# A change to a kernel

A Trainium2 kernel in raw Bass. Each change is traced through the code before it is run; then its result is given, and at the end why.

## The inputs

The reference program's inputs, by name, type and shape:

~~~text
L0_attn_x: float32 [8, 256, 128]
L0_attn_Wz: float32 [128, 128]
L0_attn_bz: float32 [128]
L0_attn_Wh: float32 [128, 128]
L0_attn_bh: float32 [128]
L0_ffn_Wqkv: float32 [6, 128, 3072]
L0_ffn_q_scale: float32 [6, 64]
L0_ffn_k_scale: float32 [6, 64]
L0_ffn_Wo: float32 [6, 1024, 128]
L0_ffn_ln_g: float32 [6, 128]
L0_ffn_ln_b: float32 [6, 128]
L0_ffn_W1: float32 [6, 128, 682]
L0_ffn_b1: float32 [6, 682]
L0_ffn_W2: float32 [6, 341, 128]
L0_ffn_b2: float32 [6, 128]
L1_attn_Wqa: float32 [128, 64]
L1_attn_Wqb: float32 [64, 128]
L1_attn_Wkva: float32 [128, 32]
L1_attn_Wkvb: float32 [32, 64]
L1_attn_Wout: float32 [128, 128]
L1_attn_bout: float32 [128]
L1_ffn_W1: float32 [8, 128, 512]
L1_ffn_b1: float32 [8, 512]
L1_ffn_W2: float32 [8, 512, 128]
L1_ffn_b2: float32 [8, 128]
L1_ffn_Wg: float32 [128, 8]
L1_ffn_bg: float32 [8]
~~~

## The kernel

This version passes the check below. Parts that the changes do not touch are left out, as marked.

~~~python
import math
from contextlib import ExitStack
import numpy as np
import concourse.bass as bass
from concourse import mybir
from concourse.bass import ds
F32 = mybir.dt.float32
BF16 = mybir.dt.bfloat16
I32 = mybir.dt.int32
U32 = mybir.dt.uint32
ALU = mybir.AluOpType
ACT = mybir.ActivationFunctionType
AX = mybir.AxisListType
P = 128
D = 128
NB, SEQ = 8, 256
NT = SEQ // P
DEPTH = 6
HEADS, DH = 16, 64
INNER = HEADS * DH
WIN = 32
NWT = P // WIN
NW = SEQ // WIN
HH = HEADS // 2
HP = HH // 2
UPB = NT * 2
FF = int(D * 4 * 2 / 3)
FC = math.ceil(FF / P)
FSZ = [min(P, FF - P * c) for c in range(FC)]
QH, KVH, QL, KVL, QD = 16, 4, 64, 32, 8
GRP = QH // KVH
NE, DFF = 8, 512
EC = DFF // P
TILES = NB * NT
TG = 4
NGR = TILES // TG
GW = TG * P
EPS = 1e-5
NEG = -1e30
MAGIC = float(0x5F3759DF)
NR_STEPS = 11
WL_STEPS = NR_STEPS + 3
LN_STEPS = NR_STEPS + 4
CONST_COLS = {}
# ... lines 45 to 49 left out
CONST_N = _at
class Signal:
    def __init__(self, sem, per=1, credit=0):
        self.sem, self.per, self.credit = sem, per, credit
    def after(self, n, k=None):
        return (n + self.credit) * self.per + (self.per if k is None else k) if self.per > 1 else n + self.credit + 1
    def start(self, eng):
        if self.credit:
            eng.sem_inc(self.sem, self.credit * self.per)
def steps(eng, count, lag):
    for s in range(lag):
        yield s, (lambda d, s=s: s >= d)
    with eng.Fori(lag, count) as s:
        yield s, (lambda d: True)
    for s in range(count, count + lag):
        yield s, (lambda d, s=s: s - d < count)
def mixed_kernel(nc, A, out):
    with ExitStack() as ctx:
        def sb(name, shape, dt=F32):
            return ctx.enter_context(nc.sbuf_tensor(name, shape, dt))
        def sig(name, per=1, credit=0):
            return Signal(ctx.enter_context(nc.semaphore(name)), per, credit)
        bank = [ctx.enter_context(nc.psum_tensor(f"bank{i}", [P, 512], F32)) for i in range(8)]
        const = sb("const", [P, CONST_N])
        def cst(name):
            a, b = CONST_COLS[name]
            return const[:, a:b]
# ... lines 77 to 94 left out
        xnF = sb("xnF", [P, NB * SEQ])
# ... lines 96 to 102 left out
        xs = sb("xs", [P, SEQ])
        sq = sb("sq", [P, HEADS, DH])
# ... lines 105 to 126 left out
        w1 = sb("w1", [P, 2 * FF])
        w2 = sb("w2", [P, FC, D])
        lngb = sb("lngb", [P, 2])
        b1c = sb("b1c", [P, 2, FC])
        b2c = sb("b2c", [P, 1])
        gs = sb("gs", [P, FC, SEQ])
# ... lines 133 to 141 left out
        ZK = GRP * P // 32
# ... lines 143 to 149 left out
        NTB = len(cpT)
# ... lines 151 to 187 left out
        ln_out = sig("ln_out", credit=1)
# ... lines 189 to 194 left out
        xs_in = sig("xs_in")
        q_mm, k_mm, v_mm = (sig(x, credit=1) for x in ("q_mm", "k_mm", "v_mm"))
# ... lines 197 to 199 left out
        q_sq, k_sq, v_ev = (sig(x, credit=2) for x in ("q_sq", "k_sq", "v_ev"))
        qt_ev, kt_ev, p_exp, pt_ev, ot_ev = (sig(x, credit=4) for x in ("qt_ev", "kt_ev", "p_exp", "pt_ev", "ot_ev"))
        q_mul, k_mul = sig("q_mul", credit=2), sig("k_mul", credit=2)
# ... lines 203 to 209 left out
        ld_wf = sig("ld_wf")
        h_mm, f_mm = sig("h_mm", per=FC, credit=2), sig("f_mm", credit=3)
        g_act, h_mul = sig("g_act", per=FC, credit=1), sig("h_mul", per=FC, credit=2)
        f_res = sig("f_res", credit=NB)
# ... lines 214 to 227 left out
        TAIL_LOADS = 9 + KVH
# ... lines 229 to 239 left out
        LA_LOADS, LF_LOADS = 8, 10
        LN_F, LN_C = 0, DEPTH * NB
        def hold(eng):
            eng.sem_inc(held.sem, 1)
        def col(t, a):
            return t[:, a:a + 1]
        def wide_turn(pe, w, g, src, bank_):
            for t in range(TG):
                mm = pe.transpose(bank_[:, t * P:(t + 1) * P], src(g * TG + t), ident)
            mm.then_inc(w_turn.sem, 1)
        def wide_stats(dve, tok, g):
            for t in range(g * TG, (g + 1) * TG):
                ins = dve.bn_stats(wst[:, t, :], tok[:, t, :])
            return ins
        def wide_normalise(dve, w, tok):
            dve.wait_ge(w_chain.sem, w_chain.after(w, 1))
            for t in range(TILES):
                ins = dve.bn_aggr(wmv[:, t, :], wst[:, t, :])
            ins.then_inc(w_chain.sem, 1)
            dve.wait_ge(w_chain.sem, w_chain.after(w, 2))
            dve.tensor_scalar(wve[:, :], wmv[:, :, 1], EPS, None, ALU.add).then_inc(w_chain.sem, 1)
            rsqrt(dve, wy[:, :], wve[:, :], wt[:, :], w_chain, w, 3)
            dve.wait_ge(w_chain.sem, w_chain.after(w))
            for g in range(NGR):
                for t in range(g * TG, (g + 1) * TG):
                    ins = dve.tensor_scalar(wnorm[:, t, :], tok[:, t, :], wmv[:, t, 0:1], wy[:, t:t + 1], ALU.subtract, ALU.mult)
                ins.then_inc(w_norm.sem, 1)
        def wide_back(pe, w, g, bank_):
            pe.wait_ge(w_norm.sem, w_norm.after(NGR * w + g))
            for t in range(TG):
                mm = pe.transpose(bank_[:, t * P:(t + 1) * P], wnorm[:, g * TG + t, :], ident)
            mm.then_inc(w_back.sem, 1)
        def wide_out(act, w, g, bank_, dst):
            act.wait_ge(w_back.sem, w_back.after(NGR * w + g))
            act.activation(dst[:, g * GW:(g + 1) * GW], bank_[:, :], ACT.Copy).then_inc(w_out.sem, 1)
        def ln_turn_in(pe, i, src, dst):
            pe.wait_ge(ln_in.sem, ln_in.after(i))
            pe.wait_ge(ln_tok.sem, ln_tok.after(i - 1))
            for t in range(NT):
                mm = pe.transpose(dst[:, t * P:(t + 1) * P], src[:, t * P:(t + 1) * P], ident)
            mm.then_inc(ln_t1.sem, 1)
        def ln_keep(act, i, src):
            act.wait_ge(ln_t1.sem, ln_t1.after(i))
            act.wait_ge(ln_stats.sem, ln_stats.after(i - 1))
            act.activation(lnk[:, :, :].rearrange("p t d -> p (t d)"), src, ACT.Copy).then_inc(ln_tok.sem, 1)
        def ln_turn_out(pe, i, dst):
            pe.wait_ge(ln_stats.sem, ln_stats.after(i))
            pe.wait_ge(ln_out.sem, ln_out.after(i - 1))
            for t in range(NT):
                mm = pe.transpose(dst[:, t * P:(t + 1) * P], lnx[:, t, :], ident)
            mm.then_inc(ln_t2.sem, 1)
# ... lines 291 to 305 left out
        def ln_normalise(dve, i, lo=0, hi=LN_STEPS):
            for k in range(lo, hi):
# ... lines 308 to 318 left out
                elif k == 2:
                    dve.wait_ge(ln_chain.sem, ln_chain.after(i, 2))
                    dve.tensor_scalar(lnve[:, :], lnmv[:, :, 1], EPS, None, ALU.add).then_inc(ln_chain.sem, 1)
                elif k < 3 + NR_STEPS:
                    rsqrt(dve, lny[:, :], lnve[:, :], lnt[:, :], ln_chain, i, 3, k - 3, k - 2)
                else:
# ... lines 325 to 329 left out
                    ins.then_inc(ln_stats.sem, 1)
        def seq_cols(b, n=SEQ, off=0):
            return ds(b * SEQ + off, n) if not isinstance(b, int) else slice(b * SEQ + off, b * SEQ + off + n)
        def shifted_copy(dve, dst, b):
            h = D // 2
            dve.tensor_copy(dst[0:h, :], uT[0:h, seq_cols(b)])
            return dve.tensor_copy(dst[h:D, 1:SEQ], uT[h:D, seq_cols(b, SEQ - 1)])
        L_T, L_S, L_P, L_O = 1, 2, 3, 4
        L_N = UPB + 1
        def units(eng, layer):
            for bs, live in steps(eng, NB, 2):
                B = layer * NB + bs
                n0 = B * UPB
                for j in range(UPB):
                    yield bs, B, j, (lambda d, j=j, live=live: live((d - j + UPB - 1) // UPB)), (lambda d, n0=n0, j=j: n0 + j - d)
        def attention_pe(pe, layer):
            for bs, B, j, live, unit in units(pe, layer):
                if live(0):
                    n, h, t = unit(0), j // NT, j % NT
                    if j == 0:
                        pe.wait_ge(xs_in.sem, xs_in.after(layer * (NB + 1) + bs))
                    xt = xs[:, t * P:(t + 1) * P]
                    pe.wait_ge(q_sq.sem, q_sq.after(n - 1))
                    pe.matmul(bank[0][:, :], xt, wqkv[:, h * 512:(h + 1) * 512], start=True, stop=True).then_inc(q_mm.sem, 1)
                    pe.wait_ge(k_mul.sem, k_mul.after(n - 1))
                    pe.matmul(bank[1][:, :], xt, wqkv[:, INNER + h * 512:INNER + (h + 1) * 512],
                              start=True, stop=True).then_inc(k_mm.sem, 1)
                if live(L_N + j) and j in (1, 3):
                    i = LN_F + B - 2
# ... lines 359 to 384 left out
                if live(0):
# ... lines 386 to 388 left out
                    if j == 0:
                        if isinstance(bs, int) and bs == 0:
                            pe.wait_ge(f_res.sem, f_res.after(B - 1))
                    if j in (1, 3) and live(L_N + j):
                        read, i = (ln_tok if j == 1 else ln_out), LN_F + B - 2
                        pe.wait_ge(read.sem, read.after(i))
                    pe.matmul(bank[2][:, :], xt, wqkv[:, 2 * INNER + h * 512:2 * INNER + (h + 1) * 512],
                              start=True, stop=True).then_inc(v_mm.sem, 1)
                if live(L_S):
                    n = unit(L_S)
# ... lines 399 to 442 left out
                    pe.wait_ge(v_ev.sem, v_ev.after(unit(0) if live(0) else n))
                    pe.wait_ge(u_res.sem, u_res.after(n - 1))
                    if j in (1, 3) and live(L_N + j) and not live(0):
                        read, i = (ln_tok if j == 1 else ln_out), LN_F + B - 2
                        pe.wait_ge(read.sem, read.after(i))
                    for c in range(HP):
                        mm = pe.matmul(bank[2][:, 0:P], wo[:, h * HP + c, :], attT[:, h * HP + c, t * P:(t + 1) * P],
                                       start=(c == 0), stop=(c == HP - 1))
                    mm.then_inc(y_mm.sem, 1)
        def attention_act(act, layer):
            for bs, B, j, live, unit in units(act, layer):
                if live(0):
                    n = unit(0)
                    act.wait_ge(k_mm.sem, k_mm.after(n))
                    act.wait_ge(sq_half.sem, sq_half.after(n - 1))
                    act.activation(sq[:, HH:, :], bank[1][:, :].rearrange("p (h d) -> p h d", d=DH), ACT.Square).then_inc(k_sq.sem, 1)
                    act.wait_ge(q_mul.sem, q_mul.after(n))
                    act.activation(sq[:, 0:HH, :], bank[0][:, :].rearrange("p (h d) -> p h d", d=DH), ACT.Square).then_inc(q_sq.sem, 1)
                if live(L_N + j) and j == 1:
                    ln_keep(act, LN_F + B - 2, bank[2][:, 0:SEQ])
                if live(L_N + j) and j == 3:
                    act.wait_ge(ln_t2.sem, ln_t2.after(LN_F + B - 2))
                    act.wait_ge(ld_wf.sem, (layer + 1) * 16 * LF_LOADS)
                    act.activation(xnF[:, seq_cols(bs - 2)], bank[2][:, 0:SEQ], ACT.Identity, bias=lngb[:, 1:2],
                                   scale=lngb[:, 0:1]).then_inc(ln_out.sem, 1)
                if live(0):
                    act.wait_ge(v_mm.sem, v_mm.after(n))
                    act.wait_ge(v_dma[j].sem, v_dma[j].after(B - 1))
                    act.activation(vS[:, j, :, :, :].rearrange("p e q d -> p q e d"),
                                   bank[2][:, :].rearrange("p (q e d) -> p q e d", e=2, d=DH), ACT.Copy).then_inc(v_ev.sem, 1)
                if live(L_P):
                    n = unit(L_P)
                    act.wait_ge(pt_mm.sem, pt_mm.after(n))
                    act.wait_ge(o_mm.sem, o_mm.after(n - 1))
                    act.activation(pT[:, :, :].rearrange("p a b -> p (a b)"), bank[6][:, :], ACT.Copy).then_inc(pt_ev.sem, 1)
                if live(L_O):
                    n = unit(L_O)
                    jj = (j - L_O) % UPB
                    h, t = jj // NT, jj % NT
                    act.wait_ge(ot_mm.sem, ot_mm.after(n))
                    act.activation(attT[:, h * HP:(h + 1) * HP, t * P:(t + 1) * P],
                                   bank[4][:, :].rearrange("p (a b) -> p a b", a=HP), ACT.Copy).then_inc(ot_ev.sem, 1)
                if live(L_S):
                    n = unit(L_S)
                    par = (j - L_S) % 2
                    act.wait_ge(s_nb.sem, s_nb.after(n))
                    act.wait_ge(pt_mm.sem, pt_mm.after(n - 2))
                    act.wait_ge(p_sum.sem, p_sum.after(n - 2))
                    for hd in range(HH):
                        ins = act.activation(pr[:, par, hd, :], bank[5][:, hd * 64:(hd + 1) * 64], ACT.Exp,
                                             scale=sc8[:, (j - L_S) % UPB, hd:hd + 1], bias=nbias[:, par, hd:hd + 1])
                    ins.then_inc(p_exp.sem, 1)
                if live(L_T):
                    n = unit(L_T)
                    jj = (j - L_T) % UPB
                    h, t = jj // NT, jj % NT
                    act.wait_ge(qt_mm.sem, qt_mm.after(n))
                    act.activation(qT[:, :, :].rearrange("p a b -> p (a b)"), bank[3][:, :], ACT.Copy).then_inc(qt_ev.sem, 1)
                    act.wait_ge(kt_mm.sem, kt_mm.after(n))
                    for e in range(2):
                        ins = act.activation(kBD[64 * e:64 * e + 64, h, :, e, WIN + t * P:WIN + (t + 1) * P],
                                             bank[4][64 * e:64 * e + 64, :].rearrange("p (a b) -> p a b", a=HP), ACT.Copy)
                    ins.then_inc(kt_ev.sem, 1)
        def attention_dve(dve, layer):
            dve.wait_ge(tabs.sem, layer + 1)
            for bs, B, j, live, unit in units(dve, layer):
                if j == 0 and isinstance(bs, int) and bs == 0:
                    dve.wait_ge(f_res.sem, f_res.after(B - 1))
                    dve.wait_ge(v_mm.sem, v_mm.after(unit(0) - 1))
                    shifted_copy(dve, xs, 0).then_inc(xs_in.sem, 1)
                def factors(lag, lo, hi):
                    if live(lag):
                        if lo == 0:
                            n = unit(lag)
                            dve.wait_ge(ss_red.sem, ss_red.after(n, 2))
                            dve.wait_ge(k_norm.sem, k_norm.after(n - 1))
                            dve.wait_ge(sc_done.sem, sc_done.after(n - 1))
                        rsqrt(dve, rn[:, :], ss[:, :], rnt[:, :], nr_chain, unit(lag), 0, lo, hi)
                def norm(at, lo, hi):
                    if j == at and live(L_N + j):
                        ln_normalise(dve, LN_F + B - 2, lo, hi)
                t = j % NT
                for m, (mm, mul, add) in enumerate(((q_mm, q_mul, q_add), (k_sq, k_mul, k_add))):
                    if live(0):
# ... lines 527 to 530 left out
                        dve.wait_ge(mm.sem, mm.after(n))
                        dve.wait_ge(add.sem, add.after(n - 1))
                        dve.tensor_tensor(t1[:, m], src, tab[:, 0, :].unsqueeze(1).broadcast_to([P, HH, DH]), ALU.mult)
                    factors(L_T, 4 + 2 * m, 5 + 2 * m)
                    if live(0):
                        dve.tensor_tensor(t2[:, m].rearrange("p h (s d) -> p h s d", s=2), swp,
                                          tab[:, 1, :].rearrange("p (s d) -> p s d", s=2).unsqueeze(1).broadcast_to([P, HH, 2, DH // 2]),
                                          ALU.mult).then_inc(mul.sem, 1)
                    factors(L_T, 5 + 2 * m, 6 + 2 * m)
                if live(L_P):
                    n, par = unit(L_P), (j - L_P) % 2
                    dve.wait_ge(p_exp.sem, p_exp.after(n))
                    dve.tensor_reduce(psm[:, par, :], pr[:, par], AX.X, ALU.add).then_inc(p_sum.sem, 1)
                norm(2, 6, 7)
                factors(L_T, 8, 9)
# ... lines 546 to 551 left out
                if live(L_S):
                    n, par = unit(L_S), (j - L_S) % 2
                    dve.wait_ge(s_mm.sem, s_mm.after(n))
                    dve.tensor_reduce(mx[:, par, :], bank[5][:, :].rearrange("p (h k) -> p h k", h=HH), AX.X, ALU.max).then_inc(s_max.sem, 1)
                if live(L_S):
                    dve.wait_ge(s_max.sem, s_max.after(n))
                    dve.wait_ge(sc_done.sem, sc_done.after(n))
                    dve.wait_ge(p_exp.sem, p_exp.after(n - 2))
                    dve.scalar_tensor_tensor(out=nbias[:, par, :], in0=mx[:, par, :], scalar=-1.0,
                                             in1=sc8[:, (j - L_S) % UPB, :], op0=ALU.mult, op1=ALU.mult).then_inc(s_nb.sem, 1)
                norm(2, 8, 9)
                if live(L_T):
                    n, jj = unit(L_T), (j - L_T) % UPB
                    dve.wait_ge(nr_chain.sem, nr_chain.after(n))
                    dve.wait_ge(p_exp.sem, p_exp.after(n - UPB))
                    dve.tensor_scalar(sc8[:, jj, :], rn[:, 0:HH], 8.0, None, ALU.mult).then_inc(sc_done.sem, 1)
                norm(2, 9, 10)
                if live(0):
                    n = unit(0)
                    dve.wait_ge(sq_half.sem, sq_half.after(n))
                    dve.wait_ge(nr_chain.sem, nr_chain.after(n - 1))
                    dve.tensor_reduce(ss[:, :], sqh[:, :, :], AX.X, ALU.add).then_inc(ss_red.sem, 1)
                norm(1, 0, 1)
                if j == UPB - 1 and live(0):
                    dve.wait_ge(v_mm.sem, v_mm.after(unit(0)))
                    shifted_copy(dve, xs, bs + 1).then_inc(xs_in.sem, 1)
                if live(0):
                    dve.wait_ge(ss_red.sem, ss_red.after(n, 1))
# ... lines 580 to 582 left out
                if live(L_P):
# ... lines 584 to 587 left out
                    dve.tensor_tensor(ob[:, par], bank[7][:, :].rearrange("p (h d) -> p h d", h=HH),
                                      rinv[:, par, :].unsqueeze(2).broadcast_to([P, HH, DH]), ALU.mult).then_inc(o_norm.sem, 1)
                norm(1, 2, 3)
                norm(2, 11, 12)
# ... lines 592 to 596 left out
                if j == 0 and live(L_N + j):
                    dve.wait_ge(u_res.sem, u_res.after(unit(L_N)))
                    dve.wait_ge(ln_t1.sem, ln_t1.after(LN_F + B - 3))
                    shifted_copy(dve, lns, bs - 2).then_inc(ln_in.sem, 1)
                if live(L_O):
                    n = unit(L_O)
                    u = uT[:, seq_cols(bs if j >= L_O else bs - 1, P, (j - L_O) % NT * P)]
                    dve.wait_ge(y_mm.sem, y_mm.after(n))
                    dve.wait_ge(u_res.sem, u_res.after(n - NT))
                    dve.tensor_tensor(u, u, bank[2][:, 0:P], ALU.add).then_inc(u_res.sem, 1)
        def attention_pool(pool, layer):
            pool.wait_ge(ld_wa.sem, (layer + 1) * 16 * LA_LOADS)
            pool.wait_ge(k_mul.sem, k_mul.after(layer * NB * UPB - 1))
            for t in range(NT):
                ins = pool.tensor_tensor(rot[:, t], rot_base[:, t], qks[:, :, :], ALU.mult)
            ins.then_inc(tabs.sem, 1)
            for bs, B, j, live, unit in units(pool, layer):
                if live(0):
                    n, par = unit(0), j % 2
                    pool.wait_ge(q_mul.sem, q_mul.after(n))
                    pool.wait_ge(qt_mm.sem, qt_mm.after(n - 2))
                    pool.tensor_tensor(qr[:, par, :].rearrange("p (h d) -> p h d", h=HH), t1[:, 0], t2[:, 0], ALU.add).then_inc(q_add.sem, 1)
                    pool.wait_ge(k_sq.sem, k_sq.after(n))
                    pool.wait_ge(q_sq.sem, q_sq.after(n))
                    pool.wait_ge(ss_red.sem, ss_red.after(n - 1, 1))
                    pool.tensor_tensor(sqh[:, :, :], sq[:, :, 0:DH // 2], sq[:, :, DH // 2:], ALU.add).then_inc(sq_half.sem, 1)
                if live(L_T):
                    n, par = unit(L_T), (j - L_T) % 2
                    pool.wait_ge(k_add.sem, k_add.after(n))
                    pool.wait_ge(nr_chain.sem, nr_chain.after(n))
                    pool.wait_ge(kt_mm.sem, kt_mm.after(n - 2))
                    pool.tensor_tensor(kr[:, par], kr0[:, :, :], rn[:, HH:].unsqueeze(2).broadcast_to([P, HH, DH]),
                                       ALU.mult).then_inc(k_norm.sem, 1)
                if live(0):
                    n = unit(0)
                    pool.wait_ge(k_mul.sem, k_mul.after(n))
                    pool.wait_ge(k_norm.sem, k_norm.after(n - 1))
                    pool.tensor_tensor(kr0[:, :, :], t1[:, 1], t2[:, 1], ALU.add).then_inc(k_add.sem, 1)
        def value_moves(h, t, j):
            for e in range(2):
                base = 64 * e
                for w in range(t * NWT, (t + 1) * NWT + 1):
                    lo = w * WIN - WIN
                    a, b = max(lo, t * P), min(lo + 2 * WIN, (t + 1) * P)
                    if w < NW and a < b:
                        yield (vBD[base + a - lo:base + b - lo, h, w, e, :, :], vS[a - t * P:b - t * P, j, e, :, :])
        def attention_sp(sp, layer):
            with sp.Fori(0, NB) as b:
                B = layer * NB + b
                for j in range(UPB):
                    n = B * UPB + j
                    sp.wait_ge(v_ev.sem, v_ev.after(n))
                    hold(sp)
                    sp.wait_ge(o_mm.sem, o_mm.after(n - 3))
                    for dst, src in value_moves(j // NT, j % NT, j):
                        sp.dma_start(dst, src).then_inc(v_dma[j].sem, 16)
        def gated_cols(s, c):
            if isinstance(s, int):
                return hT[0:FSZ[c], s % 2, c, :]
            return hT[0:FSZ[c], ds(s % 2, 1), c, :].rearrange("p m k -> p (m k)")
        def mlp_pe(pe, layer):
            pe.wait_ge(ld_wf.sem, (layer + 1) * 16 * LF_LOADS)
            pe.wait_ge(u_res.sem, u_res.after((layer + 1) * NB * UPB - 1))
            for s, live in steps(pe, NB, 1):
                B = layer * NB + s
                if live(0):
                    pe.wait_ge(ln_out.sem, ln_out.after(LN_F + B))
                    for c in range(FC):
                        pe.wait_ge(h_mul.sem, h_mul.after(B - 1, c + 1))
                        for m in range(2):
                            o = m * FF + c * P
                            mm = pe.matmul(bank[3 + c][0:FSZ[c], m * SEQ:(m + 1) * SEQ], w1[:, o:o + FSZ[c]], xnF[:, seq_cols(s)],
                                           start=True, stop=True)
                        mm.then_inc(h_mm.sem, 1)
                if live(1):
                    pe.wait_ge(h_mul.sem, h_mul.after(B - 1))
                    pe.wait_ge(f_res.sem, f_res.after(B - 2))
                    for c in range(FC):
                        mm = pe.matmul(bank[2][:, 0:SEQ], w2[0:FSZ[c], c, :], gated_cols(s - 1, c), start=(c == 0), stop=(c == FC - 1))
                    mm.then_inc(f_mm.sem, 1)
        def mlp_act(act, layer):
            with act.Fori(0, NB) as s:
                B = layer * NB + s
                for c in range(FC):
                    act.wait_ge(h_mm.sem, h_mm.after(B, c + 1))
                    act.wait_ge(h_mul.sem, h_mul.after(B - 1, c + 1))
                    act.activation(gs[0:FSZ[c], c, :], bank[3 + c][0:FSZ[c], SEQ:2 * SEQ], ACT.Gelu,
                                   bias=b1c[0:FSZ[c], 1, c:c + 1]).then_inc(g_act.sem, 1)
        def mlp_dve(dve, layer):
            dve.wait_ge(ld_wf.sem, (layer + 1) * 16 * LF_LOADS)
            for s, live in steps(dve, NB, 1):
                B = layer * NB + s
                for c in range(FC):
                    if live(0):
                        dve.wait_ge(g_act.sem, g_act.after(B, c + 1))
                        dve.wait_ge(f_mm.sem, f_mm.after(B - 2))
                        dve.scalar_tensor_tensor(out=gated_cols(s, c), in0=bank[3 + c][0:FSZ[c], 0:SEQ],
                                                 scalar=b1c[0:FSZ[c], 0, c:c + 1], in1=gs[0:FSZ[c], c, :],
                                                 op0=ALU.add, op1=ALU.mult).then_inc(h_mul.sem, 1)
                if live(1):
                    b = s - 1
                    dve.wait_ge(f_mm.sem, f_mm.after(B - 1))
                    dve.scalar_tensor_tensor(out=uT[:, seq_cols(b)], in0=bank[2][:, 0:SEQ], scalar=b2c[:, 0:1],
                                             in1=uT[:, seq_cols(b)], op0=ALU.add, op1=ALU.add).then_inc(f_res.sem, 1)
        def load_layer(sp, layer):
            def row(name):
                return A[name][ds(layer, 1)]
            half = DH // 2
            sp.wait_ge(y_mm.sem, y_mm.after(layer * NB * UPB - 1))
            hold(sp)
            for m, name in ((0, "L0_ffn_q_scale"), (2, "L0_ffn_k_scale")):
# ... lines 708 to 712 left out
            sp.dma_start(wo[:, :, :], row("L0_ffn_Wo").rearrange("l (c p) n -> p (l c) n", p=P)).then_inc(ld_wa.sem, 16)
            sp.wait_ge(f_res.sem, f_res.after(layer * NB - 1))
            hold(sp)
            full = (FC - 1) * P
            sp.dma_start(w1[:, :], row("L0_ffn_W1").rearrange("l p n -> (l p) n")).then_inc(ld_wf.sem, 16)
            v = row("L0_ffn_W2")
            sp.dma_start(w2[:, 0:FC - 1, :], v[:, 0:full, :].rearrange("l (c p) n -> p (l c) n", p=P)).then_inc(ld_wf.sem, 16)
            sp.dma_start(w2[0:FF - full, FC - 1, :], v[:, full:FF, :].rearrange("l p n -> (l p) n")).then_inc(ld_wf.sem, 16)
            v = row("L0_ffn_b1")
            for m in range(2):
                o = m * FF
                sp.dma_start(b1c[:, m, 0:FC - 1], v[:, o:o + full].rearrange("l (c p) -> p (l c)", p=P), allow_slow_non_contiguous=True).then_inc(ld_wf.sem, 16)
                sp.dma_start(b1c[0:FF - full, m, FC - 1:FC], v[:, o + full:o + FF].rearrange("l p -> p l"), allow_slow_non_contiguous=True).then_inc(ld_wf.sem, 16)
            for m, name in enumerate(("L0_ffn_ln_g", "L0_ffn_ln_b")):
                sp.dma_start(lngb[:, m:m + 1], row(name).rearrange("l p -> p l"), allow_slow_non_contiguous=True).then_inc(ld_wf.sem, 16)
            sp.dma_start(b2c[:, 0:1], row("L0_ffn_b2").rearrange("l p -> p l"), allow_slow_non_contiguous=True).then_inc(ld_wf.sem, 16)
        def tail_loads(sp):
            def load(dst, src, **how):
                sp.dma_start(dst, src, **how).then_inc(ld_tail.sem, 16)
# ... lines 732 to 744 left out
        def swap_weights(dve):
            dve.wait_ge(ld_tail.sem, 16 * TAIL_LOADS)
            dve.tensor_copy(wvb[:, :].rearrange("k (r d) -> k r d", r=KVH), wkvn[:, :, :, 1])
            dve.tensor_copy(wkb[:, 0, :].rearrange("k (r j d) -> k r j d", r=KVH, j=GRP),
                            wkvn[:, :, :, 0].unsqueeze(2).broadcast_to([KVL, KVH, GRP, QD])).then_inc(cswap.sem, 1)
            dve.wait_ge(cswap.sem, 1)
            for w in (wqb, wkb):
                ins = dve.tensor_copy(w[:, 1, :].rearrange("k (c s) -> k c s", s=2),
                                      w[:, 0, :].rearrange("k (c s) -> k c s", s=2)[:, :, ::-1])
            ins.then_inc(cswap.sem, 1)
        def xcols(t):
            return xT[:, t * P:(t + 1) * P]
# ... lines 757 to 767 left out
            def gates(g):
                pe.wait_ge(w_out.sem, w_out.after(g))
                if g >= 2:
                    pe.wait_ge(gru_b.sem, gru_b.after(g - 2))
                for m in range(2):
                    mm = pe.matmul(bank[2 * (g % 2) + m][:, :], wzh[:, m, :], xn1[:, g * GW:(g + 1) * GW], start=True, stop=True)
                mm.then_inc(zh_done.sem, 1)
            def turn(g):
                pe.wait_ge(gru_res.sem, gru_res.after(g))
                wide_turn(pe, 1, g, xcols, bank[4 + g])
# ... lines 778 to 785 left out
        def gru_act(act):
# ... lines 787 to 790 left out
            def keep(g):
                act.wait_ge(w_turn.sem, w_turn.after(g))
                act.activation(xtok[:, g * TG:(g + 1) * TG, :].rearrange("p t d -> p (t d)"), bank[4 + g][:, :],
                               ACT.Copy).then_inc(w_keep.sem, 1)
            for g in range(NGR):
                act.wait_ge(zh_done.sem, zh_done.after(g))
                if g:
                    act.wait_ge(gru_b.sem, gru_b.after(g - 1))
                act.activation(zs, bank[2 * (g % 2)][:, :], ACT.Sigmoid, bias=bzh[:, 0:1]).then_inc(z_sig.sem, 1)
                if g >= 2:
                    keep(g - 2)
# ... lines 802 to 805 left out
        def gru_dve(dve):
# ... lines 807 to 816 left out
            def scan(g):
                dve.wait_ge(z_sig.sem, z_sig.after(g))
                if g:
                    dve.wait_ge(gru_scan.sem, gru_scan.after(g - 1))
                dve.tensor_scalar(za, zs, -1.0, 1.0, ALU.mult, ALU.add).then_inc(gru_a.sem, 1)
                dve.scalar_tensor_tensor(out=zb, in0=bank[2 * (g % 2) + 1][:, :], scalar=bzh[:, 1:2], in1=zs,
                                         op0=ALU.add, op1=ALU.mult).then_inc(gru_b.sem, 1)
                dve.wait_ge(gru_a.sem, gru_a.after(g))
                dve.wait_ge(gru_b.sem, gru_b.after(g))
# ... lines 826 to 832 left out
                x = xT[:, g * GW:(g + 1) * GW]
                dve.tensor_tensor(x, x, hs, ALU.add).then_inc(gru_res.sem, 1)
            def stats(g):
                dve.wait_ge(w_keep.sem, w_keep.after(g))
                return wide_stats(dve, xtok, g)
            for g in range(NGR):
                scan(g)
                if g >= 3:
                    stats(g - 3)
            for g in range(NGR - 3, NGR):
                ins = stats(g)
            ins.then_inc(w_chain.sem, 1)
            dve.wait_ge(w_back.sem, w_back.after(NGR - 1))
            wide_normalise(dve, 1, xtok)
            dve.wait_ge(w_out.sem, w_out.after(2 * NGR - 1))
        GROUPS = ([(0, r, 0, GRP, 1) for r in range(KVH)] + [(1, r, j, 2, 2) for j in (0, 2) for r in range(KVH)])
        NG = len(GROUPS)
        G_T = 2
        O_SLOT = KVH + 2
        obank = (bank[4], bank[1])
        def lagged(g, lag, live):
            k = g - lag
            return (live(1), 1, k) if k >= 0 else (live(2), 2, k + NG)
        def lat_pe(pe):
            pe.wait_ge(ld_tail.sem, 16 * TAIL_LOADS)
            pe.wait_ge(cast_done.sem, 4)
            pe.wait_ge(cswap.sem, 2)
            pe.wait_ge(f_res.sem, f_res.after(DEPTH * NB - 1))
            low, high = bank[0][:, 0:SEQ], bank[0][:, SEQ:2 * SEQ]
            for s, live in steps(pe, NB, 2):
                for g in range(NG):
                    if live(1):
# ... lines 865 to 877 left out
                        diag = sc[:, :].rearrange("p (h b k) -> p h b k", h=nh, b=nk)[:, :, nk - 1, :]
                        pe.matmul(diag, identb[:, :], tri, start=False, stop=True, skip_group_check=True).then_inc(c_s.sem, 1)
                    ok, lag, k = lagged(g, G_T, live)
                    if ok:
                        G = NG * (s - lag) + k
# ... lines 883 to 948 left out
        def lat_act(act):
            act.preload_act_table(ACT.Exp)
            for s, live in steps(act, NB, 2):
                for g in range(NG):
                    ok, lag, k = lagged(g, G_T, live)
                    if ok:
                        G = NG * (s - lag) + k
                        act.wait_ge(c_pt.sem, c_pt.after(G))
                        used = (k - NTB) // KVH
                        act.wait_ge(c_o.sem, c_o.after(3 * (s - lag) + used))
                        act.activation(cpT[k % NTB], bank[3][:, :], ACT.Copy).then_inc(c_ptev.sem, 1)
                    if live(1):
                        G = NG * (s - 1) + g
                        t, r, j0, nh, nk = GROUPS[g]
                        act.wait_ge(c_nb.sem, c_nb.after(G))
                        act.wait_ge(c_pt.sem, c_pt.after(G - 3))
                        n = nk * P
                        for hh in range(nh):
                            ins = act.activation(cp[:, g % 3, hh * n:(hh + 1) * n], bank[5 + g % 3][:, hh * n:(hh + 1) * n],
                                                 ACT.Exp, scale=QD ** -0.5, bias=cnb[:, g % 3, hh:hh + 1])
                        ins.then_inc(c_exp.sem, 1)
                    for t, slot in ((0, 7), (1, 3)):
                        c, ok = (s - 1, live(1)) if t == 0 else (s - 2, live(2))
                        if g == slot and ok:
                            act.wait_ge(c_o.sem, c_o.after(3 * c + 2 * t))
                            act.wait_ge(c_nrm.sem, c_nrm.after(2 * (c - 1) + t))
                            act.activation(cos_[:, t, :], obank[t][:, :], ACT.Copy).then_inc(c_oev.sem, 1)
                    if live(0):
                        if g == 0:
                            ln_keep(act, LN_C + s, bank[0][:, 0:SEQ])
                        if g == 6:
                            act.wait_ge(ln_t2.sem, ln_t2.after(LN_C + s))
                            act.wait_ge(lat_mm.sem, lat_mm.after(s - 1))
                            act.activation(xnT[:, :], bank[0][:, SEQ:2 * SEQ], ACT.Copy).then_inc(ln_out.sem, 1)
                        if g == 7:
                            act.wait_ge(lat_mm.sem, lat_mm.after(s))
                            act.wait_ge(c_pq.sem, c_pq.after(s - 1))
                            act.wait_ge(c_pv.sem, c_pv.after(s - 1))
                            act.activation(cqa[:, :], bank[0][0:QL, 0:SEQ], ACT.Copy)
                            act.activation(ckva[:, :], bank[0][0:KVL, SEQ:2 * SEQ], ACT.Copy).then_inc(lat_ev.sem, 1)
                    if live(1) and g == 3:
                        b = s - 1
                        act.wait_ge(c_pv.sem, c_pv.after(b))
                        act.wait_ge(c_cv.sem, c_cv.after(b - 1))
                        act.activation(cvn[:, :, :, :].rearrange("p t r d -> p (t r d)"), bank[2][:, 0:NT * KVH * QD],
                                       ACT.Copy).then_inc(cv_ev.sem, 1)
        def lat_dve(dve):
# ... lines 996 to 999 left out
            for s, live in steps(dve, NB, 2):
                for g in range(NG):
# ... lines 1002 to 1006 left out
                    if live(1):
                        G = NG * (s - 1) + g
# ... lines 1009 to 1050 left out
                def mask_keys(j, k0, k1):
                    pool.tensor_tensor(ckm[:, j:j + 2, k0:k1], ck[:, k0:k1].unsqueeze(1).broadcast_to([P, 2, k1 - k0]),
                                       cst("rowmask")[:, j:j + 2].unsqueeze(2).broadcast_to([P, 2, k1 - k0]),
                                       ALU.mult).then_inc(c_ckm.sem, 1)
# ... lines 1055 to 1065 left out
            def values(s):
                pool.wait_ge(cv_ev.sem, cv_ev.after(s))
                hold(pool)
                pool.wait_ge(c_o.sem, c_o.after(3 * s - 1))
                hold(pool)
                pool.tensor_copy(cvp[:, :, :, 0:QD], cvn[:, :, :, :]).then_inc(c_cv.sem, 1)
# ... lines 1072 to 1077 left out
            def rows(t, r):
                return cos_[32 * r + QD:32 * r + QD + 1, t, :]
            def spread(t, r, m):
                return crs[32 * r:32 * r + 32, t, m, :]
# ... lines 1082 to 1116 left out
        def gate_act(act):
            for g in range(NGR):
                act.wait_ge(w_turn.sem, w_turn.after(NGR + g))
                act.activation(acc[:, g * GW:(g + 1) * GW], bank[g][:, :], ACT.Copy).then_inc(w_keep.sem, 1)
            for g in range(NGR):
                wide_out(act, 2, g, bank[4 + g], xnA)
            act.wait_ge(d_ch.sem, 3)
            act.activation(dexp[:, :], ddiff[:, :], ACT.Exp).then_inc(d_e.sem, 1)
            for g in range(NGR):
                act.wait_ge(d_wT.sem, d_wT.after(g))
                act.activation(dwT[:, g * GW:(g + 1) * GW], bank[4 + g][0:NE, :], ACT.Copy).then_inc(d_wTev.sem, 1)
        GATE_STEPS = 11
# ... lines 1129 to 1136 left out
            def link(ins):
                nonlocal k
                k += 1
                ins.then_inc(d_ch.sem, 1)
                dve.wait_ge(d_ch.sem, k)
            def by_expert(v):
                return v.unsqueeze(2).broadcast_to([P, TILES, NE])
# ... lines 1144 to 1170 left out
        def expert_slots(eng):
            for s, live in steps(eng, NB, 1):
                for e in range(NE):
                    yield s, e, live(0), (live(0) if e else live(1)), NE * s + e
# ... lines 1175 to 1195 left out
        def experts_act(act):
            act.preload_act_table(ACT.Gelu)
            for s, e, first, second, n in expert_slots(act):
                if first:
                    act.wait_ge(e_down.sem, e_down.after(n - 2))
                    for hb in range(2):
                        act.wait_ge(e_up.sem, e_up.after(2 * n + hb))
                        for c in range(2):
                            ch = 2 * hb + c
                            ins = act.activation(eh[:, e % 2, ch, :], bank[2 * (e % 2) + hb][:, c * SEQ:(c + 1) * SEQ], ACT.Gelu,
                                                 bias=b1e[:, e * EC + ch:e * EC + ch + 1])
                        ins.then_inc(e_gelu.sem, 1)
# ... lines 1208 to 1226 left out
        def _(sp):
# ... lines 1228 to 1231 left out
            for m, (w, b) in enumerate((("L0_attn_Wz", "L0_attn_bz"), ("L0_attn_Wh", "L0_attn_bh"))):
                sp.dma_start(wzh[:, m, :], A[w]).then_inc(ld_gru.sem, 16)
                sp.dma_start(bzh[:, m:m + 1], A[b].rearrange("(p o) -> p o", o=1), allow_slow_non_contiguous=True).then_inc(ld_gru.sem, 16)
            tail_loads(sp)
            sp.wait_ge(zeroed.sem, 2)
# ... lines 1237 to 1243 left out
            with sp.Fori(0, NB) as b:
                sp.wait_ge(e_acc.sem, e_acc.after(NE * b + NE - 1))
                hold(sp)
                sp.dma_start(out[ds(b, 1)].rearrange("b (t p) d -> p (b t) d", p=P),
                             acc[:, seq_cols(b)].rearrange("p (t d) -> p t d", t=NT)).then_inc(st_out.sem, 16)
            sp.wait_ge(st_out.sem, 16 * NB)
        @block.gpsimd
# ... lines 1251 to 1263 left out
        @block.scalar
        def _(act):
            for x in credited["act"]:
                x.start(act)
            gru_act(act)
            act.wait_ge(zeroed_dve.sem, 1)
            with act.Fori(0, DEPTH) as layer:
                act.preload_act_table(ACT.Exp)
                attention_act(act, layer)
                act.preload_act_table(ACT.Gelu)
                mlp_act(act, layer)
            lat_act(act)
            gate_act(act)
            experts_act(act)
        @block.vector
        def _(dve):
            for x in credited["dve"]:
                x.start(dve)
            dve.memset(kBD[:, :, :, :, :], 0.0)
# ... lines 1283 to 1285 left out
            dve.memset(lns[:, 0:1], 0.0)
            dve.memset(xs[:, 0:1], 0.0).then_inc(zeroed_dve.sem, 1)
            dve.wait_ge(zeroed_dve.sem, 1)
            dve.memset(cvp[:, :, :, QD:QD + 1], 1.0)
# ... lines 1290 to 1311 left out
def constants():
    c = np.zeros((P, CONST_N), np.float32)
    def put(name, v):
        a, b = CONST_COLS[name]
        c[:v.shape[0], a:b] = v.reshape(v.shape[0], b - a)
# ... lines 1317 to 1339 left out
    put("iota", np.tile(np.arange(NE, dtype=f32), (P, 1)))
# ... lines 1341 to 1343 left out
    put("band", np.tile(np.concatenate([band, edge], 0), (1, HH)).astype(f32))
# ... lines 1345 to 1350 left out
    put("causal", np.stack([np.tile(tri, (1, 4)), np.tile(np.concatenate([0.0 * tri, tri], 1), (1, 2))], 1).astype(f32))
    return c
_INS = ['L0_attn_x', 'L0_attn_Wz', 'L0_attn_bz', 'L0_attn_Wh', 'L0_attn_bh', 'L0_ffn_Wqkv', 'L0_ffn_q_scale',
# ... lines 1354 to 1356 left out
def kernel(**inputs):
# ... lines 1358 to 1362 left out
    A = {}
    for name, a in arrays.items():
        A[name] = nc.dram_tensor(f"in_{name}_dram", a.shape, mybir.dt.from_np(a.dtype), kind="ExternalInput").ap()
    out = nc.dram_tensor("out_0_dram", (NB, SEQ, D), F32, kind="ExternalOutput").ap()
# ... lines 1367 to 1370 left out
~~~

## The check

Each version is built for the chip and then run in the instruction-level simulator with its race detector on. The run must end, and the outputs must be finite and agree with the reference within bounds. A version can fail by a data race, a semaphore race, a deadlock, NaN or inf, wrong values, a read of memory that it has not written, or a refusal by the build. The simulator fills memory that was never written with NaN and refuses most reads of bytes that still belong to an earlier tile. The race detector takes semaphore waits and drains, with what follows from them, as order. Queue order serves between TensorE's matmuls and transposes, except in the row-tile case below; on another engine it does not order a compute instruction's write after an earlier compute instruction's read, whatever the distance. It also counts as data races, when nothing orders them, two engines on one PSUM bank and 32-partition quadrant, reads included; two matmuls from different row tiles of one tiling mode into one bank and quadrant; and two Pool instructions in which different Q7 cores both read or both write the same 16 partitions, the cores being counted from each operand's start partition. A wait on an engine's compute instruction covers its earlier compute instructions. Most reads of SBUF or PSUM bytes last written under another tensor's name are refused, padding included.

## Change 1, to the kernel above

~~~diff
--- before.py
+++ after.py
@@ -342,6 +342,8 @@
                 n0 = B * UPB
                 for j in range(UPB):
                     yield bs, B, j, (lambda d, j=j, live=live: live((d - j + UPB - 1) // UPB)), (lambda d, n0=n0, j=j: n0 + j - d)
+        def at_end(bs, j):
+            return isinstance(bs, int) and bs == NB + 1 and j == 2
         def attention_pe(pe, layer):
             for bs, B, j, live, unit in units(pe, layer):
                 if live(0):
@@ -449,6 +451,9 @@
                         mm = pe.matmul(bank[2][:, 0:P], wo[:, h * HP + c, :], attT[:, h * HP + c, t * P:(t + 1) * P],
                                        start=(c == 0), stop=(c == HP - 1))
                     mm.then_inc(y_mm.sem, 1)
+                if at_end(bs, j):
+                    pe.wait_ge(ld_wf.sem, (layer + 1) * 16 * LF_LOADS)
+                    mlp_up(pe, layer * NB, 0)
         def attention_act(act, layer):
             for bs, B, j, live, unit in units(act, layer):
                 if live(0):
@@ -456,8 +461,6 @@
                     act.wait_ge(k_mm.sem, k_mm.after(n))
                     act.wait_ge(sq_half.sem, sq_half.after(n - 1))
                     act.activation(sq[:, HH:, :], bank[1][:, :].rearrange("p (h d) -> p h d", d=DH), ACT.Square).then_inc(k_sq.sem, 1)
-                    act.wait_ge(q_mul.sem, q_mul.after(n))
-                    act.activation(sq[:, 0:HH, :], bank[0][:, :].rearrange("p (h d) -> p h d", d=DH), ACT.Square).then_inc(q_sq.sem, 1)
                 if live(L_N + j) and j == 1:
                     ln_keep(act, LN_F + B - 2, bank[2][:, 0:SEQ])
                 if live(L_N + j) and j == 3:
@@ -466,6 +469,8 @@
                     act.activation(xnF[:, seq_cols(bs - 2)], bank[2][:, 0:SEQ], ACT.Identity, bias=lngb[:, 1:2],
                                    scale=lngb[:, 0:1]).then_inc(ln_out.sem, 1)
                 if live(0):
+                    act.wait_ge(q_mul.sem, q_mul.after(n))
+                    act.activation(sq[:, 0:HH, :], bank[0][:, :].rearrange("p (h d) -> p h d", d=DH), ACT.Square).then_inc(q_sq.sem, 1)
                     act.wait_ge(v_mm.sem, v_mm.after(n))
                     act.wait_ge(v_dma[j].sem, v_dma[j].after(B - 1))
                     act.activation(vS[:, j, :, :, :].rearrange("p e q d -> p q e d"),
@@ -503,13 +508,12 @@
                         ins = act.activation(kBD[64 * e:64 * e + 64, h, :, e, WIN + t * P:WIN + (t + 1) * P],
                                              bank[4][64 * e:64 * e + 64, :].rearrange("p (a b) -> p a b", a=HP), ACT.Copy)
                     ins.then_inc(kt_ev.sem, 1)
+                if at_end(bs, j):
+                    act.preload_act_table(ACT.Gelu)
+                    mlp_gelu(act, layer * NB)
         def attention_dve(dve, layer):
             dve.wait_ge(tabs.sem, layer + 1)
             for bs, B, j, live, unit in units(dve, layer):
-                if j == 0 and isinstance(bs, int) and bs == 0:
-                    dve.wait_ge(f_res.sem, f_res.after(B - 1))
-                    dve.wait_ge(v_mm.sem, v_mm.after(unit(0) - 1))
-                    shifted_copy(dve, xs, 0).then_inc(xs_in.sem, 1)
                 def factors(lag, lo, hi):
                     if live(lag):
                         if lo == 0:
@@ -604,6 +608,10 @@
                     dve.wait_ge(y_mm.sem, y_mm.after(n))
                     dve.wait_ge(u_res.sem, u_res.after(n - NT))
                     dve.tensor_tensor(u, u, bank[2][:, 0:P], ALU.add).then_inc(u_res.sem, 1)
+                if at_end(bs, j):
+                    dve.wait_ge(ld_wf.sem, (layer + 1) * 16 * LF_LOADS)
+                    for c in range(FC):
+                        mlp_gate(dve, layer * NB, 0, c)
         def attention_pool(pool, layer):
             pool.wait_ge(ld_wa.sem, (layer + 1) * 16 * LA_LOADS)
             pool.wait_ge(k_mul.sem, k_mul.after(layer * NB * UPB - 1))
@@ -654,20 +662,36 @@
             if isinstance(s, int):
                 return hT[0:FSZ[c], s % 2, c, :]
             return hT[0:FSZ[c], ds(s % 2, 1), c, :].rearrange("p m k -> p (m k)")
+        def is_first(s):
+            return isinstance(s, int) and s == 0
+        def mlp_up(pe, B, s):
+            pe.wait_ge(ln_out.sem, ln_out.after(LN_F + B))
+            for c in range(FC):
+                pe.wait_ge(h_mul.sem, h_mul.after(B - 1, c + 1))
+                for m in range(2):
+                    o = m * FF + c * P
+                    mm = pe.matmul(bank[3 + c][0:FSZ[c], m * SEQ:(m + 1) * SEQ], w1[:, o:o + FSZ[c]], xnF[:, seq_cols(s)],
+                                   start=True, stop=True)
+                mm.then_inc(h_mm.sem, 1)
+        def mlp_gelu(act, B):
+            for c in range(FC):
+                act.wait_ge(h_mm.sem, h_mm.after(B, c + 1))
+                act.wait_ge(h_mul.sem, h_mul.after(B - 1, c + 1))
+                act.activation(gs[0:FSZ[c], c, :], bank[3 + c][0:FSZ[c], SEQ:2 * SEQ], ACT.Gelu,
+                               bias=b1c[0:FSZ[c], 1, c:c + 1]).then_inc(g_act.sem, 1)
+        def mlp_gate(dve, B, s, c):
+            dve.wait_ge(g_act.sem, g_act.after(B, c + 1))
+            dve.wait_ge(f_mm.sem, f_mm.after(B - 2))
+            dve.scalar_tensor_tensor(out=gated_cols(s, c), in0=bank[3 + c][0:FSZ[c], 0:SEQ],
+                                     scalar=b1c[0:FSZ[c], 0, c:c + 1], in1=gs[0:FSZ[c], c, :],
+                                     op0=ALU.add, op1=ALU.mult).then_inc(h_mul.sem, 1)
         def mlp_pe(pe, layer):
-            pe.wait_ge(ld_wf.sem, (layer + 1) * 16 * LF_LOADS)
             pe.wait_ge(u_res.sem, u_res.after((layer + 1) * NB * UPB - 1))
+            hold(pe)
             for s, live in steps(pe, NB, 1):
                 B = layer * NB + s
-                if live(0):
-                    pe.wait_ge(ln_out.sem, ln_out.after(LN_F + B))
-                    for c in range(FC):
-                        pe.wait_ge(h_mul.sem, h_mul.after(B - 1, c + 1))
-                        for m in range(2):
-                            o = m * FF + c * P
-                            mm = pe.matmul(bank[3 + c][0:FSZ[c], m * SEQ:(m + 1) * SEQ], w1[:, o:o + FSZ[c]], xnF[:, seq_cols(s)],
-                                           start=True, stop=True)
-                        mm.then_inc(h_mm.sem, 1)
+                if live(0) and not is_first(s):
+                    mlp_up(pe, B, s)
                 if live(1):
                     pe.wait_ge(h_mul.sem, h_mul.after(B - 1))
                     pe.wait_ge(f_res.sem, f_res.after(B - 2))
@@ -675,26 +699,19 @@
                         mm = pe.matmul(bank[2][:, 0:SEQ], w2[0:FSZ[c], c, :], gated_cols(s - 1, c), start=(c == 0), stop=(c == FC - 1))
                     mm.then_inc(f_mm.sem, 1)
         def mlp_act(act, layer):
-            with act.Fori(0, NB) as s:
-                B = layer * NB + s
-                for c in range(FC):
-                    act.wait_ge(h_mm.sem, h_mm.after(B, c + 1))
-                    act.wait_ge(h_mul.sem, h_mul.after(B - 1, c + 1))
-                    act.activation(gs[0:FSZ[c], c, :], bank[3 + c][0:FSZ[c], SEQ:2 * SEQ], ACT.Gelu,
-                                   bias=b1c[0:FSZ[c], 1, c:c + 1]).then_inc(g_act.sem, 1)
+            with act.Fori(1, NB) as s:
+                mlp_gelu(act, layer * NB + s)
         def mlp_dve(dve, layer):
-            dve.wait_ge(ld_wf.sem, (layer + 1) * 16 * LF_LOADS)
             for s, live in steps(dve, NB, 1):
                 B = layer * NB + s
                 for c in range(FC):
-                    if live(0):
-                        dve.wait_ge(g_act.sem, g_act.after(B, c + 1))
-                        dve.wait_ge(f_mm.sem, f_mm.after(B - 2))
-                        dve.scalar_tensor_tensor(out=gated_cols(s, c), in0=bank[3 + c][0:FSZ[c], 0:SEQ],
-                                                 scalar=b1c[0:FSZ[c], 0, c:c + 1], in1=gs[0:FSZ[c], c, :],
-                                                 op0=ALU.add, op1=ALU.mult).then_inc(h_mul.sem, 1)
+                    if live(0) and not is_first(s):
+                        mlp_gate(dve, B, s, c)
                 if live(1):
                     b = s - 1
+                    if not live(0):
+                        dve.wait_ge(f_res.sem, f_res.after(layer * NB))
+                        shifted_copy(dve, xs, 0).then_inc(xs_in.sem, 1)
                     dve.wait_ge(f_mm.sem, f_mm.after(B - 1))
                     dve.scalar_tensor_tensor(out=uT[:, seq_cols(b)], in0=bank[2][:, 0:SEQ], scalar=b2c[:, 0:1],
                                              in1=uT[:, seq_cols(b)], op0=ALU.add, op1=ALU.add).then_inc(f_res.sem, 1)
@@ -845,6 +862,7 @@
             dve.wait_ge(w_back.sem, w_back.after(NGR - 1))
             wide_normalise(dve, 1, xtok)
             dve.wait_ge(w_out.sem, w_out.after(2 * NGR - 1))
+            shifted_copy(dve, xs, 0).then_inc(xs_in.sem, 1)
         GROUPS = ([(0, r, 0, GRP, 1) for r in range(KVH)] + [(1, r, j, 2, 2) for j in (0, 2) for r in range(KVH)])
         NG = len(GROUPS)
         G_T = 2
@@ -1270,7 +1288,6 @@
             with act.Fori(0, DEPTH) as layer:
                 act.preload_act_table(ACT.Exp)
                 attention_act(act, layer)
-                act.preload_act_table(ACT.Gelu)
                 mlp_act(act, layer)
             lat_act(act)
             gate_act(act)
~~~

### Trace

1. The diff, hunk by hunk.
   - `at_end(bs, j)`: true for the Python int `bs == NB + 1 == 9`, `j == 2`.
   - `attention_pe`: at that slot, an `ld_wf` wait and `mlp_up` for sequence 0; banks 3 to 5, `w1`, `xnF`, `h_mm`.
   - `attention_act`: the Square of bank 0 into `sq[:, 0:HH]` (`q_mul`, `q_sq`) moves below `ln_keep` and the `xnF` activation.
   - `attention_act` end: Gelu table and `mlp_gelu` for sequence 0; `gs`, `g_act`.
   - `attention_dve`: the opening `xs` copy with its `f_res` and `v_mm` waits goes; `mlp_gate` for sequence 0 is added at `at_end` (`hT`, `h_mul`).
   - `mlp_pe`: loses the `ld_wf` wait, gains `hold(pe)`, skips `mlp_up` for s=0. `mlp_act` starts at 1. `mlp_dve` loses the `ld_wf` wait, skips s=0, and copies `xs` at s=8.
   - `gru_dve`: ends with an `xs` copy and `xs_in`.
   - The scalar block loses one Gelu preload.

2. Is the `xs_in` count kept? PE waits `xs_in.after(layer * (NB + 1) + bs)`, which is 9·layer + bs + 1. `gru_dve` gives 1. Each layer gives 8 at `j == UPB - 1` and 1 at s=8 of `mlp_dve`. Layer 0, bs=0 needs 1 and has 1; layer 1, bs=0 needs 10 and has 1+8+1. Equal.

3. Does the copy at s=8 read finished `uT` and overwrite a free `xs`? `f_res.after(layer * NB)` is met by the DVE instruction issued at s=1, so `uT` of sequence 0 has landed and there is no self-wait. The last reader of `xs` is the `v_mm` matmul of unit 31. DVE waited for it before its bs=7, j=3 copy. The f_res wait also covers that earlier copy as a write. Closed.

4. Which waits left with the old opening copy? It stood after `dve.wait_ge(tabs.sem, layer + 1)`, and Pool signals `tabs` only after `pool.wait_ge(ld_wa.sem, ...)`. So `xs_in` used to carry the arrival of the attention weights to PE. Now `xs_in` for a layer is raised in `mlp_dve` of the layer before, or in `gru_dve`, ahead of `tabs`. `attention_pe` goes straight from `xs_in` and `q_sq` to `pe.matmul(bank[0], xt, wqkv...)`; no `ld_wa` wait is printed in it. `load_layer` starts refilling after `y_mm`, beside the MLP. The tensor block's own body and the exact `wqkv` load line are left out, so a wait there cannot be excluded. This is a strong suspicion, not a closed one.

5. Can the moved `q_sq` make a cycle? In slot 1 ACT waits `ln_t1`: PE makes it after `k_mm`, needing `ln_in`, which DVE raises in slot 0. In slot 3 ACT waits `ln_t2`, needing `ln_stats`; the printed `norm` calls are in slots 1 and 2, before any DVE work that needs slot 3's `q_sq`. Some norm calls are left out. `n` still holds `unit(0)`, since no other assignment stands between. `sq_half.after(n - 1)` still precedes both Squares. No cycle on the printed lines.

6. What is live at bs=9? `live(d)` there is `9 - d < 8`, so d must be at least 2. `live(L_N + j)` gives (5+3)//4 = 2, true. L_T, L_S, L_P and L_O give at most 1, false. So at bs=9 only the layer norm of sequence 7 remains: turn in at j=1, turn out at j=3. `at_end` at j=2 falls between them.

7. Are banks 3, 4 and 5 free for `mlp_up` at j=2? FF = 341, FC = 3. PE's turn-in at j=1 waited `ln_in` for sequence 7, which DVE raised after `u_res` of the layer's last unit. That unit follows `y_mm`, hence the copies that produced `attT` and the earlier softmax reads. `ln_out` for sequence 0 was raised at bs=2. The `ld_wf` wait covers `w1`; ACT met it at bs=2, and DVE has its own. Closed by `pe.wait_ge(ln_in.sem, ln_in.after(i))`.

8. Does slot 2 end? PE issues `mlp_up`, ACT `mlp_gelu` waits `h_mm`, and DVE `mlp_gate` waits `g_act`. None needs slot 3. hT parity 0 is freed by `f_mm.after(B - 2)`. Counts per FC continue with s=1: (B-1+2)·3+c+1. No deadlock.

9. Who uses bank 2 after that? At j=3, bs=9, PE turns out sequence 7 into bank 2, and ACT reads it: `act.activation(xnF[:, seq_cols(bs - 2)], bank[2][:, 0:SEQ], ACT.Identity...)`, raising `ln_out` for sequence 7. PE then enters `mlp_pe`. `u_res` was met earlier. s=0 does nothing. At s=1 `mlp_up` waits `ln_out.after` for sequence 1 (long met) and `h_mul` of sequence 0. Then `f_mm` of sequence 0 waits `h_mul.after(B - 1)`, sequence 0 again, and `f_res.after(B - 2)`, the previous layer, and writes `bank[2][:, 0:SEQ]`.

10. Does anything order that write after ACT's read? Before the change, `h_mul` of sequence 0 followed `g_act` of sequence 0, which ACT issued after the slot-3 activation, so the wait covered the read. Now `mlp_gelu` for sequence 0 is issued in slot 2, ahead of slot 3's read; `h_mul` of sequence 0 proves nothing about it. ACT's later Gelu for s=1 feeds `h_mul` of sequence 1, which `f_mm` of sequence 0 does not wait for.

11. Is there another wait in `attention_pe`? `if j in (1, 3) and live(L_N + j) and not live(0)` does wait `ln_out`, but it stands with the `y_mm` matmuls, whose unit is not live at bs=9 (step 6). The other such wait is under `live(0)`. `ln_turn_out` waits only `ln_out.after(i - 1)`, sequence 6. Lines of `attention_pe` are left out; no printed line gives the order. PE first waits for sequence 7's `ln_out` in `mlp_up` at s=7, six trips too late.

12. What does that amount to? A TensorE write and a ScalarE read on the same bank, all four quadrants and the same 256 columns, without order. The Trainium skill's PSUM page says the hardware neither arbitrates nor stalls such a pair and that engines must be guarded by bank and quadrant. Six matmuls of `mlp_up` lie between in time, but that is distance, not a wait.

13. Remaining places. The `gru_dve` copy follows `w_out`, so the source is complete if `uT` is what that pass writes, on unseen lines. `hold(pe)` increments `held`, for which no printed line waits. Dropping the Gelu preload is matched by the one at `at_end`.

14. Weighing: the bank 2 conflict follows from printed waits and exists in every layer, whatever the timing. The `wqkv` read of step 4 is a second likely unordered access, met earlier if no hidden `ld_wa` wait exists. Both are the same kind of failure. Counts and progress hold, so the forecast is a data race.

Verdict before the run: it fails with a data race (chance of passing: 6 in 100).

### Result

The version failed with a data race.

~~~text
PsumBankConflict: PSUM bank conflict (core 0): PE WRITE(bank2) and the earlier Activation READ(bank2) both use PSUM bank 2, partitions 0-31, and nothing orders them: the earlier instruction is Activation instruction #547 and engine PE is only synchronized with Activation instructions through #546.
Prior Instruction I-1303 : ACT Activation wait:S[ld_wf]>=R[Activation_tmp_1262] out=[dt.float32@xnF_set+1792:[[2048, 128], [1, 256]]] in=[dt.float32@bank2_set:[[512, 128], [1, 256]], dt.float32@lngb_set+1:[[2, 128], [1, 1]], dt.float32@lngb_set:[[2, 128], [1, 1]], 0] func=ActivationFunctionType.Identity  update:S[ln_out]++1
Current Instruction I-5910 :  PE Matmult out=[dt.float32@bank2_set:[[512, 128], [1, 256]]] in=[dt.float32@hT_set:R[PE_tmp_5908][[1536, 128], [1, 256]], dt.float32@w2_set:[[384, 128], [1, 128]]] start_tensor_calc=True stop_tensor_calc=False tile_size=(128, 128) tile_position=(0, 0) 
~~~

## Trying a fix

Steps 9 to 12 found this fault. I-5910 is the first `w2` matmul of sequence 0; I-1303, Activation #547, is the bank 2 read that writes `xnF` of sequence 7. PE knows ACT only through #546. Step 4 names the other order to restore, through `ld_wa`.

~~~diff
--- before.py
+++ after.py
@@ -346,4 +346,5 @@
             return isinstance(bs, int) and bs == NB + 1 and j == 2
         def attention_pe(pe, layer):
+            pe.wait_ge(ld_wa.sem, (layer + 1) * 16 * LA_LOADS)
             for bs, B, j, live, unit in units(pe, layer):
                 if live(0):
@@ -688,4 +689,5 @@
         def mlp_pe(pe, layer):
             pe.wait_ge(u_res.sem, u_res.after((layer + 1) * NB * UPB - 1))
+            pe.wait_ge(ln_out.sem, ln_out.after(LN_F + (layer + 1) * NB - 1))
             hold(pe)
             for s, live in steps(pe, NB, 1):
~~~

The `ln_out` wait names sequence 7, so ACT's bank 2 read precedes every `f_mm` matmul. ACT reaches it after `mlp_gelu`, whose `h_mm` PE issued in slot 2, and after `ln_t2`, issued before `mlp_pe`; no cycle follows. The `ld_wa` wait repeats what `xs_in` once carried, and the next refill follows this layer's `y_mm`, so its increments stay ordered. Counts are unchanged. The remaining risk lies in left-out lines and in later layers that the failed run did not reach. Chance of passing: 82 in 100.

The patched version passed the check.

The pass confirms that the `ln_out` wait cures the fault; the patched version was not run on a chip. The wait adds more order than needed: it also holds back `mlp_up` of sequence 1, which uses banks 3 to 5. Placed after that `mlp_up`, it would keep the overlap. The cause's "the other order to restore" guesses at left-out lines, since step 4 is "not a closed one". The `ld_wa` hunk, untested alone, is not proven needed.

## Why change 1 failed

The rule, from the check and the message: two engines on one PSUM bank and quadrant need an order, and a wait on an engine's compute instruction covers the awaited instruction, the earlier compute instructions of that engine, and what these had themselves waited for. In the passing kernel `mlp_act` ran sequence 0's Gelus after all of `attention_act`, so the `h_mul` wait covered the read. Change 1 issues those Gelus in slot 2, ahead of slot 3's read, and the same wait no longer covers it.

A chip is exposed too: the Trainium skill's PSUM page says colliding readers mostly get wrong data. Whether the two overlap in time was not tried.

The trace in hindsight. The forecast was right, and by the reported cause; steps 9 to 11 decided it. The recounts hold: `live(d)` at bs=9 needs d of at least 2, FC = 3, six `mlp_up` matmuls lie between, and s=7 is six trips after s=1. Step 4's `wqkv` doubt rests on left-out lines. The failing run reported no such race before it stopped, and the patched version adds a wait there, so its pass does not show whether an unprinted order held already. The pass does settle the progress questions of steps 5 and 8, which left-out `norm` and PE lines had kept open. Step 13's `uT` source also leaned on unseen lines.

To carry over. When work is hoisted ahead of an engine's last read of a PSUM bank, check each later writer of that bank whose only order was the hoisted work's semaphore; it may need a wait on the read's own increment.
